# A change to a kernel

A Trainium2 kernel in raw Bass. Each change is traced through the code before it is run; then its result is given, and at the end why.

## The inputs

From the reference program:

~~~python
kernel_name = 'mk_xattn_ffn_d4_seqx_r8_c213b9'
~~~

The reference program's inputs, by name, type and shape:

~~~text
x: float32 [32, 64, 128]
ctx_1024: float32 [32, 64, 128]
_lenS2: int32 [32]
mask_BxS2_bk0: bool [32, 64]
L0_xattn_igate_w: float32 [4, 384]
L0_xattn_igate_b: float32 [4]
L0_xattn_fgate_w: float32 [4, 384]
L0_xattn_fgate_b: float32 [4]
L0_xattn_out_w: float32 [128]
L0_ffn_router_w: float32 [8, 128]
L0_ffn_w1: float32 [8, 256, 128]
L0_ffn_b1: float32 [8, 256]
L0_ffn_w2: float32 [8, 128, 256]
L0_ffn_b2: float32 [8, 128]
L1_xattn_Wq: float32 [128, 1024]
L1_xattn_Wk: float32 [128, 1024]
L1_xattn_Wv: float32 [128, 1024]
L1_xattn_Wo: float32 [1024, 128]
L1_xattn_q_norm_w: float32 [64]
L1_xattn_k_norm_w: float32 [64]
L1_ffn_gate_w: float32 [8, 128]
L1_ffn_up_w: float32 [8, 128, 128]
L1_ffn_up_b: float32 [8, 128]
L1_ffn_down_w: float32 [8, 128, 128]
L1_ffn_down_b: float32 [8, 128]
L1_ffn_sh_up_w: float32 [128, 128]
L1_ffn_sh_up_b: float32 [128]
L1_ffn_sh_down_w: float32 [128, 128]
L1_ffn_sh_down_b: float32 [128]
L2_xattn_sa_wq: float32 [128, 1024]
L2_xattn_sa_wk: float32 [128, 1024]
L2_xattn_sa_wv: float32 [128, 1024]
L2_xattn_sa_wo: float32 [1024, 128]
L2_xattn_sa_bo: float32 [128]
L2_xattn_ca_wq: float32 [128, 1024]
L2_xattn_ca_wk: float32 [128, 1024]
L2_xattn_ca_wv: float32 [128, 1024]
L2_xattn_ca_wo: float32 [1024, 128]
L2_xattn_ca_bo: float32 [128]
L2_xattn_ln1_g: float32 [128]
L2_xattn_ln1_b: float32 [128]
L2_xattn_ln2_g: float32 [128]
L2_xattn_ln2_b: float32 [128]
L2_xattn_ln3_g: float32 [128]
L2_xattn_ln3_b: float32 [128]
L2_xattn_fc1_w: float32 [128, 512]
L2_xattn_fc1_b: float32 [512]
L2_xattn_fc2_w: float32 [512, 128]
L2_xattn_fc2_b: float32 [128]
L2_ffn_ternary_weight: int32 [128, 128]
L2_ffn_bias: float32 [128]
L2_ffn_act_scale: float32 []
L3_xattn_Wq: float32 [128, 128]
L3_xattn_bq: float32 [128]
L3_xattn_Wk: float32 [128, 128]
L3_xattn_bk: float32 [128]
L3_xattn_Wv: float32 [128, 128]
L3_xattn_bv: float32 [128]
L3_xattn_Wo: float32 [128, 128]
L3_xattn_bo: float32 [128]
L3_ffn_W_in: float32 [128, 512]
L3_ffn_b_in: float32 [512]
L3_ffn_W_out: float32 [512, 128]
L3_ffn_b_out: float32 [128]
~~~

## The kernel

This version passes the check below. Parts that the changes do not touch are left out, as marked.

~~~python
from contextlib import ExitStack
import concourse.bass as bass
from concourse import mybir
F32 = mybir.dt.float32
I32 = mybir.dt.int32
U32 = mybir.dt.uint32
U8 = mybir.dt.uint8
ALU = mybir.AluOpType
ACT = mybir.ActivationFunctionType
AX = mybir.AxisListType.X
ABSMAX = bass.bass_isa.ReduceOp.absmax
P = 128
# ... lines 13 to 15 left out
PAIRS = TILES // 2
# ... lines 17 to 38 left out
    def __init__(self, index, units, before, sems, reps=PAIRS, ring=6, shift=0, banks=None):
# ... lines 40 to 73 left out
def build_program(nc, wpack, x_in, ctxT_in, rows_in, moeb_in, lens_in, mask_in, tern_in, scale_in, out,
                  layers=8):
    es = ExitStack()
    with es:
# ... lines 78 to 376 left out
        def running_maxima(v, f):
            here = slice(P * f, P * f + P)
            v.tensor_tensor(lstm_g[:, here], lstm_ig[:, here], lstm_cs[:, here], ALU.subtract).then_inc(g_made, 1)
            v.drain()
            v.tensor_tensor_scan(lstm_G[:, here], restart_neg[0:64, here], lstm_g[:, here], -NEG, ALU.add, ALU.max)
            v.drain()
            v.tensor_tensor(lstm_rhs[32:64, f, :, :, :],
                            lstm_G[32:64, here].rearrange("p (b q) -> p b q", b=2)[:, :, None, :]
                            .to_broadcast([32, 2, 4, S]),
                            neg_hsel[32:64, None, :, None].to_broadcast([32, 2, 4, S]), ALU.mult) \
                .then_inc(rhs_made, 1)
            v.tensor_tensor(lstm_m[0:32, here], lstm_cs[0:32, here], lstm_G[0:32, here], ALU.add) \
                .then_inc(m_made, 1)
        def first_vector(v):
# ... lines 391 to 450 left out
            running_maxima(v, 0)
# ... lines 452 to 514 left out
                    pe.wait_ge(rows_taken, 2)
                for g, name in enumerate("ab"):
                    pe.wait_ge(*s.bank_free(0, f"q{name}{p}"))
                for u in range(2):
                    for b in range(2):
                        c = (2 * u + b) * S
                        for g, name in enumerate("ab"):
                            bk = bank(s.bank(f"q{name}{p}"))
                            ins = pe.matmul(bk[b * S:(b + 1) * S, u * P:(u + 1) * P],
                                            ctxT_all[g * S:(g + 1) * S, PT * p + c:PT * p + c + S],
                                            lstm_q[p % 2][g * S:(g + 1) * S, :, c:c + S], start=True, stop=True)
                            if u and b:
                                ins.then_inc(banks_filled, 1)
                pe.drain().then_inc(inputs_used, 1)
            def exponents(p):
                pe.wait_ge(*lhs_made.at(p, 1))
                pe.wait_ge(rhs_made, 1 if p < 4 else 2)
                pe.wait_ge(*s.bank_free(0, f"arg{p}"))
                bk = bank(s.bank(f"arg{p}"))
                for u in range(2):
                    t = 2 * p + u
                    for b in range(2):
                        ins = pe.matmul(bk[b * S:(b + 1) * S, u * PT:(u + 1) * PT], lstm_lhs[:, t, b * S:(b + 1) * S],
                                        lstm_rhs[:, t // 8, b, :, :], start=True, stop=True)
                ins.then_inc(banks_filled, 1)
            def heads(p):
                pe.wait_ge(*s.emptied(0, f"qb{p}"))
                pe.wait_ge(*v_taken.at(p, 1))
                pe.wait_ge(*s.bank_free(0, f"n{p}"))
                bk = bank(s.bank(f"n{p}"))
                for u in range(2):
                    for h in range(4):
                        a = u * 4 + h
                        for b in range(2):
                            ins = pe.matmul(bk[b * S:(b + 1) * S, 33 * a:33 * a + 33],
                                            lstm_C[p % 2][b * S:(b + 1) * S, a * S:(a + 1) * S],
                                            lstm_v[p % 2][b * S:(b + 1) * S, a, :], start=True, stop=True)
                ins.then_inc(banks_filled, 1)
            pe.wait_ge(center_made, 1)
            pe.wait_ge(xt_stored, PAIRS + 1)
            values(0)
            pe.wait_ge(rows_taken, 1)
            exponents(0)
            products(0)
            for p in range(PAIRS):
                if p in (0, 2):
                    f = p // 2
                    pe.wait_ge(m_made, f + 1)
                    pe.transpose(em_bank[:, 32 * f:32 * f + 32], lstm_m[0:32, P * f:P * f + P], ident[0:32, 0:32]) \
                        .then_inc(em_filled, 1)
                if p + 1 < PAIRS:
                    values(p + 1)
                    exponents(p + 1)
                    products(p + 1)
                heads(p)
                if p == PAIRS - 1:
                    pe.wait_ge(*s.emptied(0, f"n{p - 2}"))
                    keep_busy(pe, s.bank(f"n{p - 2}"), 4)
                if p >= 2:
                    turn_normed(pe, g_of(s, p) - 1)
        def lstm_tensor_late(pe):
            turn_normed(pe, g_of(lstm, PAIRS - 1))
        def lstm_scalar(act):
            s = lstm
            def values(p):
                act.wait_ge(*v_filled.at(p, 1))
                act.activation(lstm_v[p % 2][:, :, 0:32], v_bank.rearrange("p (g e) -> p g e", e=32), ACT.Copy) \
                    .then_inc(v_taken.sem, 1)
            def decay(p):
                act.wait_ge(banks_filled, s.filled(0, f"arg{p}"))
                act.activation(lstm_D[p % 2], bank(s.bank(f"arg{p}")), ACT.Exp).then_inc(act_emptied, 1)
                act.drain().then_inc(decay_made.sem, 1)
            def queries(p):
                act.wait_ge(xt_stored, p + 2)
                act.wait_ge(inputs_used, p)
                for h in range(2):
                    act.activation(lstm_q[p % 2][:, h, :], cols(xT_all, p), ACT.Copy, scale=qmask[:, h:h + 1])
                act.drain().then_inc(staged, 1)
            def maxima(f):
                act.wait_ge(em_filled, f + 1)
# ... lines 595 to 604 stand in the diff
                    maxima(1)
                if p + 1 < PAIRS:
                    values(p + 1)
                    if p >= 1:
                        act.wait_ge(*s.emptied(0, f"qb{p - 1}"))
                    decay(p + 1)
                if p + 2 < PAIRS:
                    queries(p + 2)
                act.wait_ge(banks_filled, s.filled(0, f"n{p}"))
                if p >= 2:
                    act.wait_ge(*hvar_made.at(p - 2, 1))
                bk = bank(s.bank(f"n{p}"))[:, 0:264].rearrange("p (g e) -> p g e", e=33)
                act.activation(lstm_hv[p % 2], bk[:, :, 32], ACT.Abs).then_inc(sums_made.sem, 1)
                act.activation(lstm_s[p % 2], bk[:, :, 0:32], ACT.Square).then_inc(squared.sem, 1)
                if p >= 2:
                    store_turned(act, g_of(s, p) - 1, p - 2)
        def lstm_scalar_late(act):
            store_turned(act, g_of(lstm, PAIRS - 1), PAIRS - 2)
        def lstm_vector(v, opening):
            s = lstm
            def decayed(p):
                v.wait_ge(*decay_made.at(p, 1))
                for g, name in enumerate("ab"):
                    v.wait_ge(banks_filled, s.filled(0, f"q{name}{p}"))
                    own = [t[p % 2].rearrange("p (u k) -> p u k", u=2)[:, :, P * g:P * g + P] for t in (lstm_C, lstm_D)]
                    v.scalar_tensor_tensor(out=own[0], in0=bank(s.bank(f"q{name}{p}"))[:, 0:PT]
                                           .rearrange("p (u k) -> p u k", u=2), scalar=32.0 ** -0.5, in1=own[1],
                                           op0=ALU.mult, op1=ALU.mult).then_inc(dve_emptied, 1)
            def sums(p):
                v.wait_ge(em_made, 1 + p // 4)
                v.wait_ge(*sums_made.at(p, 1))
                hv = lstm_hv[p % 2]
                v.tensor_tensor(hv, hv, lstm_em[:, 8 * p:8 * p + 8], ALU.max)
                v.drain()
                v.tensor_scalar(hv, hv, 1e-8, 1e18, ALU.add, ALU.min)
                v.drain()
                v.scalar_tensor_tensor(out=lstm_ht, in0=hv, scalar=1e-5, in1=hv, op0=ALU.mult, op1=ALU.mult)
                v.wait_ge(*squared.at(p, 1))
                v.reduce_sum(lstm_hs, lstm_s[p % 2], AX)
                v.drain()
                v.scalar_tensor_tensor(out=lstm_ht, in0=lstm_hs, scalar=1.0 / 32, in1=lstm_ht, op0=ALU.mult,
                                       op1=ALU.add).then_inc(hvar_made.sem, 1)
            def scale(p):
                v.wait_ge(*hroot_made.at(p, 1))
                if p >= 2:
                    v.wait_ge(*weighted.at(p - 2, 1))
                v.tensor_tensor(lstm_n[p % 2].rearrange("p (g e) -> p g e", e=32),
                                bank(s.bank(f"n{p}"))[:, 0:264].rearrange("p (g e) -> p g e", e=33)[:, :, 0:32],
                                lstm_hq[:, :, None].to_broadcast([P, 8, 32]), ALU.mult).then_inc(dve_emptied, 1)
                v.drain().then_inc(scaled.sem, 1)
            def residual(p):
                v.wait_ge(*weighted.at(p, 1))
                v.tensor_tensor(pair(x_all, p), lstm_w[p % 2], pair(x_all, p), ALU.add)
                v.drain()
                norm_stats(v, pair(x_all, p))
            def ending(p):
# ... lines 661 to 669 stand in the diff
            decayed(1)
            for p in range(PAIRS):
                v.drain()
                sums(p)
                if p >= 1:
                    residual(p - 1)
# ... lines 676 to 681 stand in the diff
            residual(PAIRS - 1)
            opening[1](v)
            ending(PAIRS - 1)
        def lstm_pool(g):
            s = lstm
            def constants():
                g.affine_select(out=headmask[:], in_=headmask[:], compare_op=ALU.is_ge, fill=0.0, base=0,
                                pattern=[[-8, 16]], channel_multiplier=1)
                g.drain()
                g.affine_select(out=headmask[:], in_=headmask[:], compare_op=ALU.is_ge, fill=0.0, base=7,
                                pattern=[[8, 16]], channel_multiplier=-1)
                g.iota(ix[:].rearrange("p u e -> p (u e)").bitcast(I32), [[1, 16]], base=0, channel_multiplier=0)
                g.iota(xs[:, 0:S].bitcast(I32), [[1, S]], base=0, channel_multiplier=0)
                g.drain()
                g.tensor_copy(iota8[:], ix[:].rearrange("p u e -> p (u e)").bitcast(I32))
                g.tensor_copy(iseq[:], xs[:, 0:S].bitcast(I32))
                g.drain().then_inc(consts_made, 1)
            def queries(p):
                g.wait_ge(xt_stored, p + 2)
                if p >= 2:
                    g.wait_ge(inputs_used, p)
                g.tensor_tensor(lstm_q[p % 2], cols(xT_all, p)[:, None, :].to_broadcast([P, 2, PT]),
                                qmask[:, :, None].to_broadcast([P, 2, PT]), ALU.mult)
                g.drain().then_inc(staged, 1)
            def spread(p):
                f, t = p // 4, 2 * (p % 4)
                g.wait_ge(g_made, f + 1)
                g.tensor_tensor(lstm_lhs[0:32, 2 * p:2 * p + 2, :],
                                lstm_g[0:32, None, P * f:P * f + P].to_broadcast([32, 2, P]),
                                tsel[0:32, t:t + 2, None].to_broadcast([32, 2, P]), ALU.mult)
                g.drain().then_inc(lhs_made.sem, 1)
            def selectors(f, lo, hi):
                g.tensor_copy(lstm_lhs[64:128, 8 * f + lo:8 * f + hi, :].rearrange("p t (b k) -> p (t b) k", b=2),
                              ident[64:128, None, 64:128].to_broadcast([64, 2 * (hi - lo), S]))
                g.drain()
                g.tensor_copy(lstm_lhs[32:64, 8 * f + lo:8 * f + hi, :],
                              tsel[32:64, lo:hi, None].to_broadcast([32, hi - lo, P]))
                g.drain()
            g.wait_ge(selectors_made, 1)
            g.tensor_copy(lstm_rhs[64:128].rearrange("p f b h q -> p (f b h) q"),
                          causal[64:128, None, :].to_broadcast([64, 16, S]))
            g.drain()
            g.tensor_copy(lstm_rhs[0:32].rearrange("p f b h q -> p (f b) h q"),
                          hsel[0:32, None, :, None].to_broadcast([32, 4, 4, S]))
            g.drain()
            selectors(0, 0, 4)
            queries(0)
            spread(0)
            spread(1)
            selectors(0, 4, 8)
# ... lines 732 to 739 stand in the diff
                g.tensor_tensor(lstm_hq, lstm_ht, nhalf[:, 0:8], ALU.pow).then_inc(hroot_made.sem, 1)
                if p >= 1:
                    take_root(g, s, p - 1, 1)
# ... lines 743 to 748 stand in the diff
                    stage_inputs(g, moe0, 0)
        lg = small[:, 0:16].rearrange("p (u e) -> p u e", u=2)
        mx8 = small[:, 16:32].rearrange("p (u e) -> p u e", u=2)
        ds8 = small[:, 32:48].rearrange("p (u e) -> p u e", u=2)
        es8 = small[:, 48:64].rearrange("p (u e) -> p u e", u=2)
        idxf = small[:, 64:68].rearrange("p (u e) -> p u e", u=2)
        tsum = small[:, 68:70]
        wtop = small[:, 70:74].rearrange("p (u e) -> p u e", u=2)
        comb = small[:, 80:98].rearrange("p (u e) -> p u e", u=2)
        comb2 = small[:, 100:116].rearrange("p (u e) -> p u e", u=2)
        combT = small[:, 128:384]
        hT = work[:, 0:4096].rearrange("p (c t) -> p c t", t=PT)
        prod = work[:, 4096:6144].rearrange("p (u e d) -> p u e d", u=2, e=8)
        def moe(s):
            asked = Handoff("m0_exp_asked", 1)
            given = Handoff("m0_exp_given", 1)
            comb_ready = Handoff("m0_comb_ready", 1)
            upw = w("m0_up").rearrange("p (c f) -> p c f", f=P)
            dnw = w("m0_down").rearrange("p (c f) -> p c f", f=D)
            def tensor(pe):
                def first_free(ring, i, p, name):
                    if ring.names.index(name) < ring.ring:
                        if ring is s.last:
                            return s.body.last_in(ring.bank(name))
                        if isinstance(p, int):
                            return lstm.last_in(ring.bank(name))
                    return ring.bank_free(i, name)
                def part(ring, i, p):
                    g = g_of(s, p)
                    pe.wait_ge(staged, g + 1 - PAIRS)
                    for name in ring.names:
                        if ring is s.last and prog[att1][4][0](pe, name):
                            continue
                        if name == "combT":
                            pe.wait_ge(*comb_ready.at(p, 1))
                        settle(pe)
                        pe.wait_ge(*first_free(ring, i, p, name))
                        bk = bank(ring.bank(name))
                        if name == "route":
                            for u in range(2):
                                ins = pe.matmul(bk[:, 8 * u:8 * u + 8], xs[:, u * P:(u + 1) * P], w("m0_router"),
                                                start=True, stop=True)
                        elif name == "combT":
                            for u in range(2):
                                ins = pe.transpose(bk[0:8, u * P:(u + 1) * P], comb[:, u, 0:8], ident[:])
                        elif name.startswith("up"):
                            j = int(name[2:])
                            for c in range(2):
                                ins = pe.matmul(bk[:, c * PT:(c + 1) * PT], upw[:, 2 * j + c, :], xs[:],
                                                start=True, stop=True)
                        else:
                            j = int(name[4:])
                            settle(pe)
                            pe.wait_ge(*ring.emptied(i, f"up{2 * j + 1}"))
                            for u in range(2):
                                for e in range(2):
                                    for c in range(2):
                                        k = 2 * (2 * j + e) + c
                                        ins = pe.matmul(bk[:, (2 * u + e) * D:(2 * u + e + 1) * D],
                                                        hT[:, k, u * P:(u + 1) * P], dnw[:, k, :], start=(c == 0),
                                                        stop=(c == 1))
                        ins.then_inc(banks_filled, 1)
                        if name == "up7":
                            pe.drain().then_inc(inputs_used, 1)
                        if name == "up1" and ring is s.body and isinstance(p, int):
                            lstm_tensor_late(pe)
                        if name == "down2":
                            turn_normed(pe, g)
                        if name == "down3":
                            pe.wait_ge(*ring.emptied(i, "combT"))
                            for u in range(2):
                                ins = pe.matmul(ybank[:, u, :], combT[0:8, u * P:(u + 1) * P], moeb[0:8, 0, :],
                                                start=True, stop=True)
                            ins.then_inc(y_filled, 1)
                pe.wait_ge(weights_in[weight_group[s]], 16)
                part(s.body, 0, 0)
                with pe.Fori(1, PAIRS - 1) as p:
                    part(s.body, p, p)
                pe.wait_ge(weights_in[weight_group[att1]], 16)
                part(s.last, 0, PAIRS - 1)
# ... lines 829 to 1853 left out
        def ffn_scalar(act):
# ... lines 1855 to 1881 left out
            ins.then_inc(h3["spread"].sem, 2)
# ... lines 1883 to 1967 left out
        h3["spread"] = Handoff("l3_spread", 2)
# ... lines 1969 to 1989 left out
        def att3_scores(pe, ring, i, p, u):
            pe.wait_ge(*h3["spread"].at(p, u + 1))
# ... lines 1992 to 2136 left out
        def att3_pool(g, ring, i):
            g.wait_ge(*ring.emptied(i, "qk"))
            for u in range(2):
                g.tensor_tensor(kx[:, 2 * u:2 * u + 2, :, :],
# ... lines 2141 to 2143 left out
                    .then_inc(h3["spread"].sem, 1)
# ... lines 2145 to 2650 left out
~~~

## The check

Each version is built for the chip and then run in the instruction-level simulator with its race detector on. The run must end, and the outputs must be finite and agree with the reference within bounds. A version can fail by a data race, a semaphore race, a deadlock, NaN or inf, wrong values, a read of memory that it has not written, or a refusal by the build. The simulator fills memory that was never written with NaN and refuses most reads of bytes that still belong to an earlier tile.

## Change 1, to the kernel above

~~~diff
--- before.py
+++ after.py
@@ -595,10 +595,10 @@
                 act.activation(lstm_em[:, 32 * f:32 * f + 32], em_bank[:, 32 * f:32 * f + 32], ACT.Exp, scale=-1.0) \
                     .then_inc(em_made, 1)
             values(0)
+            decay(0)
             logarithms_by(act, 1)
             act.wait_ge(selectors_made, 1)
             queries(1)
-            decay(0)
             maxima(0)
             for p in range(PAIRS):
                 if p == 2:
@@ -661,9 +661,8 @@
                 v.wait_ge(xt_filled, g_of(s, p) + BUMP)
                 norm_apply(v, pair(x_all, p), xn, root(s, p, 1)).then_inc(xn_ready, 1)
             magnitudes(v, 1)
+            decayed(0)
             forget_sums(v, 1)
-            decayed(0)
-            running_maxima(v, 1)
             v.wait_ge(rest_in, 96)
             v.tensor_scalar(lstm_ow.rearrange("p (u d) -> p u d", u=2), row("out_w"), 1.0, None, ALU.add) \
                 .then_inc(ow_made, 1)
@@ -676,6 +675,8 @@
                 scale(p)
                 if p + 2 < PAIRS:
                     decayed(p + 2)
+                if p == 0:
+                    running_maxima(v, 1)
                 if p >= 1:
                     ending(p - 1)
             opening[0](v)
@@ -732,8 +733,6 @@
             spread(2)
             spread(3)
             selectors(1, 0, 8)
-            for p in range(4, PAIRS):
-                spread(p)
             g.wait_ge(ow_made, 1)
             for p in range(PAIRS):
                 g.wait_ge(*hvar_made.at(p, 1))
@@ -743,6 +742,9 @@
                 g.wait_ge(*scaled.at(p, 1))
                 g.tensor_tensor(lstm_w[p % 2], lstm_n[p % 2].rearrange("p (u d) -> p u d", u=2),
                                 lstm_ow.rearrange("p (u d) -> p u d", u=2), ALU.mult).then_inc(weighted.sem, 1)
+                if p < 2:
+                    spread(2 * p + 4)
+                    spread(2 * p + 5)
                 if p == 2:
                     constants()
                 if p + 2 == PAIRS:
~~~

### Trace

1. The hunks in order.
 - Scalar queue: `decay(0)` moves ahead of `logarithms_by(act, 1)`. It reads bank arg0, writes `lstm_D[0]`, and increments `act_emptied` and `decay_made`.
 - Vector opening: `decayed(0)` moves ahead of `forget_sums(v, 1)`, and `running_maxima(v, 1)` leaves.
 - Vector loop: `running_maxima(v, 1)` returns at p == 0 after `decayed(2)`. It touches `lstm_g`, `lstm_G`, `lstm_rhs[32:64, 1]`, `lstm_m`, `g_made`, `rhs_made` and `m_made`.
 - Pool opening: spreads 4 and up are removed.
 - Pool loop: spreads 4, 5 follow the weighting at p = 0, and 6, 7 at p = 1. They touch `lstm_lhs[0:32]` and `lhs_made`.

2. Are all spreads kept? `f = p // 4` takes values 0 and 1, and the tables hold 16 tiles, so PAIRS is 8. The old loop ran 4..7. The new one issues 2*0+4=4, 5, then 2*1+4=6, 7. The order 0..7 is kept, so `lhs_made.at(p, 1)` keeps its meaning. Each spread drains before its increment, and `selectors(1, 0, 8)` still precedes them.

3. Does the scalar queue stall at `decay(0)`? It waits for bank arg0. TensorE reaches `exponents(0)` after `values(0)`, `rows_taken` 1, `lhs_made` 1 and `rhs_made` 1. The last two come from pool spread(0) and from `running_maxima(v, 0)` in `first_vector`. Scalar `values(0)` still comes first. Nothing printed in that chain needs `logarithms_by(act, 1)` or `queries(1)`.

4. Does Vector stall at `decayed(0)`? It needs `decay_made` 1 and the banks qa0 and qb0, filled by `products(0)`. Pool `queries(0)` is before spread(0). Scalar `queries(1)` waits `inputs_used` 1.
 A wait `pe.wait_ge(rows_taken, 2)` stands inside `products` under a condition that is left out. If it applied to p = 0 and the second increment came from `forget_sums(v, 1)`, Vector would wait on itself. If it applies to p = 1, or if `magnitudes` increments, there is no cycle. The bodies of both helpers are left out, so this stays a risk and not a finding.

5. Is `m_made` 2 reached? TensorE waits for it at p = 2. Vector issues `running_maxima(v, 1)` after `decayed(2)`, which needs arg2, qa2 and qb2. TensorE fills those at its p = 1 step, before the wait. Scalar `decay(2)` at p = 1 waits for qb0 to be emptied, which `decayed(0)` did. `maxima(1)` on the scalar queue at p = 2 follows `em_filled` 2, and `decay(2)` is already behind it. No circle forms.

6. Could Vector p = 0 itself stall? `sums(0)` needs `em_made` 1 and `sums_made` 1; the scalar queue delivers these after `maxima(0)`, `decay(1)`, `queries(2)` and n0. `queries(2)` needs `inputs_used` 2, from `products(0)`. `scale(0)` needs `hroot_made` 1, which Pool gives after `hvar_made` 1. Pool's `ow_made` wait is met before Vector's loop.

7. Could the pool spreads block Vector? Pool at p = 0 increments `weighted`, then waits `g_made` 2. Vector gets there after `scale(0)` and `decayed(2)`, neither of which waits for a later pool step. At p = 1 `hroot_made` follows and `scale(1)` proceeds. At p = 1 the g_made wait is already met. TensorE wants `lhs_made` 5 in `exponents(4)`, issued at p = 3, and 7 at p = 5. Spreads 6, 7 come after `scaled` 2. This closes without a cycle.

8. Is same-engine data visible? The Trainium skill's VectorE page warns that a DRAIN between ops does not itself make a read-after-write safe without a semaphore or an intervening op. In `running_maxima` explicit `v.drain()` calls stand between subtract, scan and readers. `lstm_cs` from `forget_sums` now has many ops and loop drains before its read. TensorE reads `lstm_rhs[:, 1]` only after `rhs_made` 2, whose last printed reader is pair 4 onward. `sums(4)` reads f = 1 of `lstm_em` after `em_made` 2.

9. Do bank counts shift? `decayed` and `scale` keep their mutual order on `dve_emptied`, and `running_maxima` has no such increment. Decays stay in order on `act_emptied`. The row banks have their own counter `rows_taken`. Whether scratch of the logarithms or `lstm_ig`, `lstm_cs` shares bytes with `lstm_D`, `lstm_C`, `lstm_n` or `lstm_s` is decided in unprinted lines.

10. Weighing: no printed line yields a fault. The riskiest access is Vector's earlier read of qa0 and qb0, closed by `banks_filled` and `decay_made`; the remaining doubt is the hidden `rows_taken` condition, which would deadlock, then hidden aliasing, which would race. A pass is the forecast.

Verdict before the run: it passes the check (chance of passing: 70 in 100).

### Result

The version passed the check. It also gave the right result on a Trainium2 chip.

## Why change 1 passed

A near version deadlocked:

~~~text
DeadlockException: Deadlock detected!
simulate(): machine quiescent with 19 timeline(s) still parked — deadlock:
  Core 0: PL waits for DVE, DVE waits for PL.
  The program has branches, so an instruction said to be still to come may never run.
  Core 0: PL is stuck at I-159 (TensorTensor, kernel.py:710): g_made (Sem132) is 1 and must be >= 2. DVE I-736 (TensorTensor, kernel.py:379) would add 1, but comes 5 instructions after I-729, where DVE is stuck.
[cut]
~~~

From that version to this one:

~~~diff
--- before.py
+++ after.py
@@ -734,6 +734,4 @@
             spread(3)
             selectors(1, 0, 8)
-            for p in range(4, PAIRS):
-                spread(p)
             g.wait_ge(ow_made, 1)
             for p in range(PAIRS):
@@ -745,4 +743,7 @@
                 g.tensor_tensor(lstm_w[p % 2], lstm_n[p % 2].rearrange("p (u d) -> p u d", u=2),
                                 lstm_ow.rearrange("p (u d) -> p u d", u=2), ALU.mult).then_inc(weighted.sem, 1)
+                if p < 2:
+                    spread(2 * p + 4)
+                    spread(2 * p + 5)
                 if p == 2:
                     constants()
~~~

The riskiest spot is the mutual wait between Vector and Pool. `running_maxima(v, 1)` now runs only after `scale(0)`, and `scale(0)` waits for `hroot_made`, which Pool raises inside its own pair loop. Pool's `spread(4)` waits with `g.wait_ge(g_made, f + 1)` for 2, and that second increment is the first instruction of `running_maxima(v, 1)`.

The near version kept `for p in range(4, PAIRS): spread(p)` ahead of Pool's loop. Its message names Pool's TensorTensor stuck with `g_made` at 1 where 2 is needed, and Vector's I-736, which would supply it, behind the stuck I-729. The printed part of the message does not name the semaphore at I-729, but it says that Vector waits for Pool. The wait for `hroot_made` in `scale(0)` is the only printed wait on a Pool increment in Vector's p = 0 step before `running_maxima(v, 1)`.

In this version `spread(4)` and `spread(5)` follow Pool's `hroot_made` and `weighted` increments for pair 0. Vector therefore gets past `scale(0)` and `decayed(2)`, neither of which needs a later Pool step, and raises `g_made` to 2. `exponents(4)`, which needs `lhs_made` 5, is issued only at TensorE's p = 3. The deciding rule comes from the code and the message: each queue runs in order, so a wait must not precede the increment that its supplier needs.

The trace in hindsight. Steps 6 and 7 decided it: Pool gives `hroot_made` 1 before its `g_made` wait, and Vector reaches `g_made` 2 with no later Pool step. Step 10 named the earlier read of qa0 and qb0 as riskiest, while the near run shows that the order of steps 6 and 7 was the fragile one.

Steps 4 and 9 rested on left-out lines: the condition before `rows_taken` 2, the helper bodies and any shared scratch bytes. The pass shows no deadlock from the first and no race or wrong value reported from the second. The chip run gave the right result too, though one run does not prove that every timing is safe. The remark in step 9 that row banks have their own counter is a guess.

To carry over. When a producer is moved behind a wait on another engine's loop, check that engine's queue for a wait on that producer standing ahead of the increment the moved code needs.
